# A change to a kernel

A Trainium2 kernel in raw Bass. Each change is traced through the code before it is run; then its result is given, and at the end why.

## The kernel

This version passes the check below. Parts that the changes do not touch are left out, as marked.

~~~python
import math
from contextlib import ExitStack
import numpy as np
import concourse.bass as bass
from concourse import mybir
F32 = mybir.dt.float32
F32R = mybir.dt.float32r
ALU = mybir.AluOpType
ACT = mybir.ActivationFunctionType
AX = mybir.AxisListType
P = 128
D = 512
DC = D // P
BATCH, SEQ = 2, 512
TOK = BATCH * SEQ
TT = TOK // P
QT = SEQ // P
KVH0, G0, HD0 = 8, 4, 128
SCALE0 = float(HD0) ** -0.5
WQ0, WK0, WV0, WO0 = 0, 2048, 2560, 3072
WCOLS = 5120
KVH1, G1, HD1 = 8, 4, 16
SCALE1 = 0.25
# ... lines 24 to 30 stand in the diff
INT0, INT1 = 1792, 1376
NT0 = INT0 // P
NT1 = -(-INT1 // P)
# ... lines 34 to 36 left out
DROPPED = -1.6e38
TAKEN = -3.0e38
EPS = 1e-5
SPLIT_PASSES = ((0, 0), (0, 1), (1, 0))
def build_kernel(nc, x, attn0_w, ffn0_w, mean_w, attn1_w, ffn1_w, ad_rows, quant, consts, rope0, rope1, out):
    ctx = ExitStack()
    with ctx:
        def sem(name):
            return ctx.enter_context(nc.semaphore(name))
        with nc.sbuf_tensor("XT", [P, 8192], F32R) as XT:
            pass
        XT1 = ctx.enter_context(nc.sbuf_tensor("XT1", [P, 4096], F32R))
        SG = ctx.enter_context(nc.sbuf_tensor("SG", [P, 8192], mybir.dt.bfloat16))
        AF = ctx.enter_context(nc.sbuf_tensor("AF", [P, 19300], F32))
        with nc.sbuf_tensor("AR", [P, 25600], F32R) as AR:
            pass
        AR1 = ctx.enter_context(nc.sbuf_tensor("AR1", [P, 10240], F32R))
        BF = ctx.enter_context(nc.sbuf_tensor("BF", [P, 15360], F32))
        PS = ctx.enter_context(nc.psum_tensor("PS", [P, 8, 512], F32))
        scr = nc.dram_tensor("rope_scratch", (BATCH, 5, 2, P, SEQ), F32, kind="Internal").ap()
        def f32(view):
            return view.bitcast(F32)
        y = AF[:, 0:4096].rearrange("p (t d) -> p t d", t=TT)
        ident = AF[:, 4096:4224]
# ... lines 61 to 73 left out
        base = 4608
# ... lines 75 to 107 left out
        W1 = {"q": AR1[:, 0:4096].rearrange("p (s h c k) -> p s h c k", s=2, h=4, c=DC),
              "k": AR1[:, 4096:5120].rearrange("p (s c k) -> p s c k", s=2, c=DC),
# ... lines 110 to 116 stand in the diff
        S1 = [AF[:, base:base + 8192].rearrange("p (h k) -> p h k", h=16),
# ... lines 118 to 149 stand in the diff
        s_x = sem("s_x")
        s_out = sem("s_out")
        def wait(eng, s, v):
            if isinstance(v, int) and v <= 0:
                return
            eng.wait_ge(s, v)
        def mm3(dst, lhs, rhs, n, flags=True, more=False, first=True):
# ... lines 157 to 166 left out
        def turn_pe(pe, k):
            for t in range(TT):
                pe.wait_ge(T["fed"], TT * k + t + 1)
                wait(pe, T["low"], TT * k + t - 1 if t >= 2 else TT * k)
# ... lines 171 to 173 left out
            pe.wait_ge(T["low"], TT * (k + 1))
        def turn_act(act, k):
            for t in range(TT):
                act.wait_ge(T["turned"], TT * k + t + 1)
                nc.scalar.activation(xT[:, 0, :, t * P:(t + 1) * P],
                                     PS[:, t % 2, :].rearrange("p (c k) -> p c k", c=DC),
                                     ACT.Copy).then_inc(T["high"], 1)
        def turn_dve(dve, k, t):
            dve.wait_ge(T["high"], TT * k + t + 1)
            nc.vector.tensor_tensor(xT[:, 1, :, t * P:(t + 1) * P],
                                    PS[:, t % 2, :].rearrange("p (c k) -> p c k", c=DC),
                                    f32(xT[:, 0, :, t * P:(t + 1) * P]), ALU.subtract).then_inc(T["low"], 1)
        def norm_stats(dve, k, place, t, sem_added, n_added):
            dve.wait_ge(sem_added, n_added)
            nc.vector.bn_stats(stats[:, t, :], y[:, t, :]).then_inc(N["stats"], 1)
            dve.wait_ge(N["stats"], TT * (k - 1) + place + 1)
            nc.vector.bn_aggr(mv[:, t, :], stats[:, t, :]).then_inc(N["aggr"], 1)
        def norm_dve(dve, k, turns=True, meanwhile=lambda: None):
            a, v = TT * (k - 1), 6 * (k - 1)
            dve.wait_ge(N["aggr"], a + TT)
            nc.vector.tensor_scalar(var, mv[:, :, 1], EPS, None, ALU.add).then_inc(N["var"], 1)
# ... lines 195 to 202 left out
            nc.vector.tensor_scalar(nwt, nwt, -0.5, 1.5, ALU.mult, ALU.add).then_inc(N["var"], 1)
# ... lines 204 to 206 left out
            for t in range(TT):
                nc.vector.tensor_scalar(y[:, t, :], y[:, t, :], mv[:, t, 0:1], rstd[:, t:t + 1],
                                        ALU.subtract, ALU.mult).then_inc(T["fed"], 1)
# ... lines 210 to 226 left out
        def w_piece(kind, h, layer1=False):
            if layer1:
                src, dst = w_piece(kind, h)
# ... lines 230 to 237 left out
        def split_hi(act, A, kind, g, h=0):
            src, dst = w_piece(kind, h, A is not A0)
# ... lines 240 to 250 left out
        def split_lo(pool, A, kind, g, h=0):
            src, dst = w_piece(kind, h, A is not A0)
# ... lines 253 to 256 left out
        def upcoming(g, u, last_group):
            b, j = u // QT, (u + 1) % QT
            step = 1 if j > 0 else 2
# ... lines 260 to 311 left out
        def pe_attn0(pe):
            def body(g, first, last_group):
                for u in range(NU):
# ... lines 315 to 320 left out
                    for h in range(G0):
                        dst = PS[:, h // 2, (h % 2) * 256 + lo * P:(h % 2) * 256 + 256]
# ... lines 323 to 378 left out
        def act_attn0(act):
# ... lines 380 to 397 left out
            def mean_abs(g, s):
                act.wait_ge(A0["mean_d"], 6 * g + s + 1)
                wait(act, A0["mean_sum"], 6 * (g - 1) + s + 1 + 1)
                nc.scalar.activation(mch[:, s % 2, 0, :], mch[:, s % 2, 0, :], ACT.Abs,
                                     accum_out=part[:, s:s + 1]).then_inc(A0["mean_abs"], 1)
# ... lines 403 to 417 left out
            def body(g, first, last_group):
                for u in range(NU):
# ... lines 420 to 431 left out
                    for h in range(G0):
                        sl = Sm[:, u % 2, h, k0 * P:256]
                        last = nc.scalar.activation(sl, sl, ACT.Exp, bias=negmax[:, h:h + 1], scale=SCALE0,
                                                    accum_out=rsum[:, h:h + 1])
# ... lines 436 to 455 left out
        def pool_attn0(pool):
# ... lines 457 to 459 left out
            def pnorm(n, i):
# ... lines 461 to 506 left out
        def dve_attn0(dve):
# ... lines 508 to 548 left out
            def body(g, first, last_group):
                for u in range(NU):
# ... lines 551 to 560 left out
                    src = PS[:, 0:2, :].rearrange("p a (h k) -> p (a h) k", h=2)[:, :, k0 * P:256]
# ... lines 562 to 699 left out
        def ffn_sign(act, F, j, s):
            act.wait_ge(F["d"], j + 1)
            nc.scalar.activation(raww[:, s, 0], raww[:, s, 0], ACT.Sign).then_inc(F["sign"], 1)
        def ffn_w13_hi(act, F, j, s):
            act.wait_ge(F["w"], j + 1)
            wait(act, F["gate"], 2 * (j - 1))
            nc.scalar.activation(W13[:, s, 0].rearrange("p m c k -> p (m c k)"), raww[:, s, 0, 0:1024],
                                 ACT.Copy).then_inc(F["w13_hi"], 1)
# ... lines 708 to 714 left out
        def act_ffn(act, F, nt, diff):
# ... lines 716 to 720 left out
            def w2_hi(j, s):
                wait(act, F["down"], TT * (j - 1))
                nc.scalar.activation(W2[:, s, 0], raww[:, s, 0, 1024:1536], ACT.Copy).then_inc(F["w2_hi"], 1)
            def silu(j, b, tile_scale):
                act.wait_ge(F["gate"], 2 * j + b + 1)
                wait(act, F["h"], 2 * (j - 1) + b + 1)
                nc.scalar.activation(sg[:, b], PS[:, 2 * b, :], ACT.Silu, scale=tile_scale).then_inc(F["silu"], 1)
            def h_hi(j, s, b):
                act.wait_ge(F["h"], 2 * j + b + 1)
                wait(act, F["down"], TT * (j - 1))
                nc.scalar.activation(hT[:, s, 0, b * SEQ:(b + 1) * SEQ], hh[:, b], ACT.Copy).then_inc(F["h_hi"], 1)
# ... lines 732 to 746 left out
        def dve_ffn(dve, F, nt, diff, k):
# ... lines 748 to 759 left out
            def yadd(j, t):
                dve.wait_ge(F["down"], TT * j + t + 1)
                nc.vector.tensor_tensor(y[:, t, :], PS[:, 4 + t % 4, :], y[:, t, :], ALU.add).then_inc(F["yadd"], 1)
# ... lines 763 to 777 left out
        def pe_ffn(pe, F, nt):
# ... lines 779 to 792 left out
            def body(j, s, first):
                gate(j, s, 0)
                gate(j, s, 1)
                if not first:
                    down(j - 1, 1 - s)
            tiles(pe, nt, body)
# ... lines 799 to 805 stand in the diff
        NB = 2 * TT
        TILES1 = [0, 1, 2, 3, 5, 6, 7, 4]
        def tile_of(x):
            n = x // 2
            i = TILES1[n] % QT if x < NB else 0
            return n, i, x % 2, (i + 1) * P
        def before(x):
# ... lines 813 to 818 stand in the diff
            assert NT0 % 2 == 0 and WO0 == 2 * FCOLS
            sp.wait_ge(F0["w2_lo"], NT0 - 1)
            sp.dma_start(raw[:, 0:WO0], attn1_w[:, 0:WO0]).then_inc(A1["raw_qkv"], 16)
            sp.wait_ge(F0["yadd"], TT * NT0)
# ... lines 823 to 829 stand in the diff
                sp.wait_ge(R1["lo"], r + 1)
                for s in range(2):
                    sp.dma_start(scr[b, j, s], f32(rq[:, r % 2, s, :])).then_inc(A1[f"stored{r % 2}"], 16)
# ... lines 833 to 853 stand in the diff
                b, j = r // 5, r % 5
                if j < 4:
# ... lines 856 to 864 left out
                    continue
                pe.wait_ge(A1["wv_lo"], 1)
# ... lines 867 to 885 stand in the diff
                for kb in range(i + 1):
                    tn = tcount(x, q, kb)
                    wait(pe, A1["pt"], tn - 1)
                    for h in range(G1):
# ... lines 890 to 895 left out
            def product(x, q, kb):
                n, i, hf, W = tile_of(x)
                tn = tcount(x, q, kb)
                kv = 4 * hf + q
                pe.wait_ge(A1["pt"], tn + 1)
                if kv == 0 and kb == 0:
                    pe.wait_ge(A1["vz"], n // QT + 1)
# ... lines 903 to 906 left out
            def project(n):
                pe.wait_ge(A1["wo_lo"], 1)
                pe.wait_ge(A1["o_lo"], n + 1)
                wait(pe, A1["yadd"], n)
                mm3(PS[:, 7, :], lambda a, c: OT1[:, a, c, :], lambda m, c: W1["o"][:, m, c, :], G1)\
# ... lines 912 to 917 stand in the diff
                    project((xp - 1) // 2)
                if 0 <= xp < NB and tile_of(xp)[1] > 0:
                    pe.wait_ge(A1["cut"], before(xp) + 1)
                    nc.tensor.matmul(PS[:, 7, 0:1], ones, flag_row, start=True, stop=True)\
# ... lines 922 to 934 left out
        def act_attn1(act):
            split_hi(act, A1, "o", 0)
            def swap(r):
                src = PS[:, 6 + r % 2, :]
# ... lines 939 to 941 left out
                nc.scalar.activation(qs[64:128, r % 2, :], src[0:64, :], ACT.Copy).then_inc(R1["swap"], 1)
            swap(0)
            for r in range(NI):
# ... lines 945 to 948 left out
                nc.scalar.activation(rq[:, r % 2, 0, :], rot, ACT.Copy).then_inc(R1["hi"], 1)
                t = r - 2
                if t < 0:
                    continue
# ... lines 953 to 977 stand in the diff
                n, i, hf, W = tile_of(x)
                act.wait_ge(A1["nmax"], x + 1)
                un = 4 * x + q
                if un >= 2:
                    xx, qq = (x, q - 2) if q >= 2 else (x - 1, q + 2)
                    act.wait_ge(A1["turned"], tcount(xx, qq, tile_of(xx)[1]) + 1)
                for h in range(G1):
                    hd = 4 * q + h
                    kw = {} if i > 0 else {"accum_out": rsum1[:, hd:hd + 1]}
# ... lines 987 to 1010 stand in the diff
                    n = (x - 3) // 2
                    act.wait_ge(A1["pv"], tcount(x - 1, 0, 0))
# ... lines 1013 to 1036 stand in the diff
            for k in ("k", "v", "o"):
                split_lo(pool, A1, k, 0)
            pool.wait_ge(A1["tables"], 16)
# ... lines 1040 to 1042 left out
            def norm(x, q):
                n, i, hf, W = tile_of(x)
                pool.wait_ge(A1["rinv"], 4 * x + q + 1)
# ... lines 1046 to 1068 stand in the diff
            dve.wait_ge(A1["tables"], 16)
            def cos(r):
                dve.wait_ge(R1["swap"], r + 1)
# ... lines 1072 to 1074 left out
            for r in range(NI):
# ... lines 1076 to 1079 left out
                v.tensor_tensor(rot, tcos, qs[:, r % 2, :], ALU.add).then_inc(R1["rot"], 1)
                if r + 1 < NI:
                    cos(r + 1)
                dve.wait_ge(R1["hi"], r + 1)
                v.tensor_tensor(rq[:, r % 2, 1, :], rot, f32(rq[:, r % 2, 0, :]), ALU.subtract)\
# ... lines 1085 to 1095 stand in the diff
                dve.wait_ge(A1["tiny"], tiny[0])
            def evac(x, q):
                n, i, hf, W = tile_of(x)
                if x >= 2:
                    dve.wait_ge(A1["exp"], 4 * (x - 2) + q + 1)
# ... lines 1101 to 1116 stand in the diff
                    return
                N = stat_keys(i)
                dve.wait_ge(A1["stat"], 16 * before(x) + 16)
                me, mo, ve, vo = (stat6[:, :, k] for k in (1, 4, 2, 5))
                step(v.tensor_tensor(st["msum"], me, mo, ALU.add))
# ... lines 1122 to 1130 left out
                step(v.tensor_scalar(st["step"], st["spread"], ztab[:, i - 1:i], None, ALU.mult))
                step(v.tensor_scalar(st["nslope"], st["spread"], ztab[:, 2 + i:3 + i], None, ALU.mult))
                v.scalar_tensor_tensor(st["nthr"][:, x % 2], st["msum"], -0.5, st["step"], ALU.mult, ALU.add)\
                    .then_inc(A1["thr"], 1)
            def update(x, r):
# ... lines 1136 to 1142 stand in the diff
                    step(v.tensor_tensor(st["drop"], before_a, a, ALU.subtract))
                    step(v.tensor_tensor(st["scaled"], st["step"], st["drop"], ALU.mult))
                    step(v.scalar_tensor_tensor(st["scaled"], st["nslope"], PRIOR, st["scaled"], ALU.mult, ALU.add))
                    step(v.tensor_tensor(st["square"], st["drop"], st["drop"], ALU.mult))
                    step(v.tensor_scalar(st["square"], st["square"], PRIOR, None, ALU.add))
                    step(v.reciprocal(st["square"], st["square"]))
                    step(v.tensor_tensor(st["scaled"], st["scaled"], st["square"], ALU.mult))
                    step(v.tensor_scalar(st["err"], a, aim, None, ALU.subtract))
                    step(v.tensor_tensor(st["step"], st["scaled"], st["err"], ALU.mult))
# ... lines 1152 to 1193 stand in the diff
                step(v.tensor_copy(flag_int, PS[0:1, 7, 0:1]))
                good = dve.value_load(flag_int)
# ... lines 1196 to 1202 stand in the diff
                            v.max(best[:, h, 0:8], wk)
                            dve.drain()
                            v.match_replace(wk, best[:, h, 0:8], wk, TAKEN)
# ... lines 1206 to 1212 left out
                v.tensor_copy(flag_row, flag_row).then_inc(A1["tau"], 1)
            def final(x, q):
                n, i, hf, W = tile_of(x)
                dve.wait_ge(A1["exp"], 4 * x + q + 1)
                if i > 0:
                    for h in range(4 * q, 4 * q + 4):
                        pr = P1[:, q % 2, h % 4, 0:W]
                        last = v.scalar_tensor_tensor(pr, S1[x % 2][:, h, 0:W], st["tau"][:, x % 2, h:h + 1], pr,
                                                      ALU.is_ge, ALU.mult, accum_out=rsum1[:, h:h + 1])
                    last.then_inc(A1["final"], 1)
                    dve.wait_ge(A1["final"], 4 * before(x) + q + 1)
                v.reciprocal(rinv1[:, 4 * q:4 * q + 4], rsum1[:, 4 * q:4 * q + 4]).then_inc(A1["rinv"], 1)
            for x in range(-1, NB + 2):
                xp = x - 1
# ... lines 1227 to 1250 stand in the diff
                        dve.wait_ge(A1["pv"], tcount(xp, 0, 0))
                    dve.wait_ge(A1["tiny"], 1)
                    dst = Vz.rearrange("p j (v c) -> p j v c", c=P + HD1)[:, :, :, 0:HD1]
                    src = Vc[:, b * QT:(b + 1) * QT, :].rearrange("p j (v c) -> p j v c", c=HD1)
                    v.tensor_copy(dst, src).then_inc(A1["vz"], 1)
                if topk:
                    resolve(xp)
                elif 0 <= xp < NB:
                    v.memset(st["tau"][:, xp % 2], 0.0).then_inc(A1["tau"], 1)
                for q in range(4):
                    if 0 <= xp < NB:
# ... lines 1262 to 1267 stand in the diff
        block = ctx.enter_context(nc.Block())
        @block.sync
        def _(sp):
            for t in range(TT):
                sp.dma_start(y[:, t, :], x[t * P:(t + 1) * P, :]).then_inc(s_x, 16)
            sp.dma_start(ident, consts[:, 0:128]).then_inc(s_const, 16)
            sp.dma_start(mask0, consts[:, 128:384]).then_inc(s_const, 16)
            sp.dma_start(AF[:, base + WCOLS:base + WCOLS + 1024], rope0).then_inc(s_const, 16)
            sp_attn0(sp)
            def free0(sp, slot):
                assert 2 * FCOLS <= WCOLS
                if slot == 0:
                    for k, count in (("q", G0), ("k", 1), ("v", 1), ("o", 1)):
                        sp.wait_ge(A0[f"w{k}_lo"], count * KVH0)
# ... lines 1282 to 1354 left out
def _constants():
    i = np.arange(P)
    ident = np.eye(P, dtype=np.float32)
# ... lines 1358 to 1365 stand in the diff
        return np.concatenate([np.cos(ang), np.sin(ang) * sign], axis=1).astype(np.float32)
    half0 = HD0 // 2
    f0 = (np.float32(10000.0) ** (-np.arange(half0, dtype=np.float32) / np.float32(half0))).astype(np.float32)
    f1 = (np.float32(1.0) / np.float32(10000.0) ** (np.arange(0, HD1, 2, dtype=np.float32) / np.float32(HD1)))
# ... lines 1370 to 1377 left out
    return 0.5 * (lo + hi)
def _quantiles():
# ... lines 1380 to 1387 stand in the diff
def _layout(i):
    wq, wk, wv = (_chunks(np.asarray(i[k])) for k in ("L0_attn_wq", "L0_attn_wk", "L0_attn_wv"))
    wo = np.asarray(i["L0_attn_wo"]).reshape(KVH0, G0, P, D).transpose(0, 2, 1, 3).reshape(KVH0, P, G0 * D)
# ... lines 1391 to 1397 left out
        return np.concatenate([g, u, w2.T.reshape(nt, P, D)], axis=2)
# ... lines 1399 to 1415 left out
    rows = np.broadcast_to(a("L1_ffn_ad")[None, :], (P, D))
    consts, rope0, rope1 = _constants()
# ... lines 1418 to 1432 left out
~~~

## The check

Each version is built for the chip and then run in the instruction-level simulator with its race detector on. The run must end, and the outputs must be finite and agree with the reference within bounds. A version can fail by a data race, a semaphore race, a deadlock, NaN or inf, wrong values, a read of memory that it has not written, or a refusal by the build. The simulator fills memory that was never written with NaN and refuses most reads of bytes that still belong to an earlier tile.

## Change 1, to the kernel above

~~~diff
--- before.py
+++ after.py
@@ -24,7 +24,10 @@
 TOPK = 128
 RESOLVED = P * 16
 WINDOW = 15
-AIM = TOPK - (WINDOW + 1) // 2
+SIDE = (WINDOW + 1) // 2
+AIM = TOPK
+BIG = 2.0 ** 126
+NONE = 99.0
 ROUNDS = 4
 PRIOR = 8.0
 ACC_OF = (0, 1, 0, 2)
@@ -110,7 +113,9 @@
               "v": AR1[:, 5120:6144].rearrange("p (s c k) -> p s c k", s=2, c=DC),
               "o": AR1[:, 6144:10240].rearrange("p (s h k) -> p s h k", s=2, h=4)}
         qst = XT1.rearrange("p (r h k) -> p r h k", r=2, h=16)
-        sgn = SG.rearrange("p (h k) -> p h k", h=16)
+        above = SG[:, 0:1536].rearrange("p (r k) -> p r k", r=3)
+        causal_big = SG[:, 1536:2048]
+        ident_b, big_b, negbig_b = SG[:, 2048:2176], SG[:, 2176:2304], SG[:, 2304:2432]
         kst = AR1[:, 0:4096].rearrange("p (h k) -> p h k", h=KVH1)
         OT1 = AR1[:, 4096:5120].rearrange("p (s h k) -> p s h k", s=2, h=4)
         ident_r, mask_r = AR1[:, 5120:5248], AR1[:, 5248:5376]
@@ -118,32 +123,34 @@
               BF[:, 0:8192].rearrange("p (h k) -> p h k", h=16)]
         rq = BF[:, 0:2048].bitcast(F32R).rearrange("p (r s k) -> p r s k", r=2, s=2)
         Vz = BF[:, 8192:12800].rearrange("p (j k) -> p j k", j=QT)
-        X1 = BF[:, 12800:13824].rearrange("p (r k) -> p r k", r=2)
+        work = BF[:, 12800:13312]
         o = base + 8192
         P1 = AF[:, o:o + 4096].rearrange("p (r h k) -> p r h k", r=2, h=4)
         PT1 = AF[:, o + 4096:o + 5120].rearrange("p (r k) -> p r k", r=2)
         Vc = AF[:, o + 5120:o + 6144].rearrange("p (t k) -> p t k", t=TT)
         assert o + 6144 <= 19300
-        X_even, X_odd = X1[:, 0], [X1[:, 1], AF[:, o + 5120:o + 5632]]
+        bigs = AF[:, base + WCOLS + 1280:base + WCOLS + 1920]
         small = BF[:, 13824:15360]
         names16 = ("nslope", "step", "drop", "scaled", "square", "err", "spread", "msum", "mdiff", "vsum")
         st = {n: small[:, 16 * k:16 * k + 16] for k, n in enumerate(names16)}
         o = 16 * len(names16)
         acc = small[:, o:o + 48].rearrange("p (r h) -> p r h", r=3)
         o += 48
+        st["thr"] = small[:, o:o + 16]
+        o += 16
         for n in ("nthr", "rmax", "nmax", "tau"):
             st[n] = small[:, o:o + 32].rearrange("p (r h) -> p r h", r=2)
             o += 32
         stat6 = small[:, o:o + 96].rearrange("p (h s) -> p h s", h=16)
         ztab = small[:, o + 96:o + 102]
-        iota16 = small[:, o + 104:o + 120]
-        best = small[:, o + 128:o + 384].rearrange("p (h s) -> p h s", h=16)
-        hit = small[:, o + 384:o + 640].rearrange("p (h s) -> p h s", h=16)[:, :, 0:WINDOW]
-        val = small[:, o + 640:o + 896].rearrange("p (h s) -> p h s", h=16)[:, :, 0:WINDOW]
-        flag_row = small[:, o + 896:o + 897]
-        flag_int = small[0:1, o + 897:o + 898].bitcast(mybir.dt.int32)
-        assert o + 898 <= 1280
-        junk = [AF[:, base + 14336:base + 14592].bitcast(mybir.dt.bfloat16), small[:, 1280:1536].bitcast(mybir.dt.bfloat16)]
+        at_tau, at_gap = small[:, o + 102:o + 118], small[:, o + 118:o + 134]
+        flag_row = small[:, o + 134:o + 135]
+        flag_int = small[0:1, o + 135:o + 136].bitcast(mybir.dt.int32)
+        o += 136
+        best, hit, val, gap = (small[:, o + 256 * k:o + 256 * k + 256].rearrange("p (h s) -> p h s", h=16) for k in range(4))
+        o += 1024
+        assert o <= 1536
+        junk = [AF[:, base + 14336:base + 14592].bitcast(mybir.dt.bfloat16), BF[:, 13312:13568].bitcast(mybir.dt.bfloat16)]
         rsum1, rinv1 = AF[:, 4528:4544], AF[:, 4544:4560]
         s_const = sem("s_const")
         s_ready = sem("s_ready")
@@ -799,7 +806,7 @@
             down(nt - 1, (nt - 1) % 2)
         A1 = names("a1", "raw_qkv", "raw_wo", "wq_hi", "wq_lo", "wk_hi", "wk_lo", "wv_hi", "wv_lo", "wo_hi", "wo_lo",
                    "tables", "vproj", "v", "vz", "stored0", "stored1", "kst", "qst0", "qst1", "mask", "mask_r",
-                   "scores", "evac", "tiny", "stat", "nmax", "thr", "acc", "cut", "below", "below_odd", "pick", "tau",
+                   "ring_full", "ring_free", "kneg", "above", "tiny", "stat", "nmax", "thr", "acc", "cut", "tau",
                    "flag_ps", "exp", "final", "rinv", "pnorm", "turned", "pt", "pv", "o_hi", "o_lo", "yproj", "yadd")
         R1 = names("r1", "proj", "swap", "cos", "sin", "rot", "hi", "lo")
         NI = 5 * BATCH
@@ -813,6 +820,12 @@
             return sum(1 for v in range(x) if tile_of(v)[1] > 0)
         def stat_keys(i):
             return P * min(i, 2)
+        def scored(x, h):
+            return 16 * x + 32 * before(x - 1) + h
+        def listed(x, h, side):
+            return 16 * min(x + 2, NB) + 32 * before(x) + 2 * h + side
+        def keys_read(x):
+            return (listed(x, 15, 1) if tile_of(x)[1] > 0 else scored(x, 15)) + 1
         def tcount(x, q, kb):
             return sum(4 * (tile_of(v)[1] + 1) for v in range(x)) + q * (tile_of(x)[1] + 1) + kb
         def sp_attn1(sp):
@@ -823,7 +836,9 @@
             sp.dma_start(raw[:, WO0:WCOLS], attn1_w[:, WO0:WCOLS]).then_inc(A1["raw_wo"], 16)
             sp.dma_start(AF[:, rope1_at:rope1_at + 1024], rope1).then_inc(A1["tables"], 16)
             sp.dma_start(ztab, quant[:, 0:6]).then_inc(A1["mask"], 16)
-            sp.dma_start(iota16, quant[:, 8:24]).then_inc(A1["mask"], 16)
+            sp.dma_start(at_tau, quant[:, 8:24]).then_inc(A1["mask"], 16)
+            sp.dma_start(at_gap, quant[:, 24:40]).then_inc(A1["mask"], 16)
+            sp.dma_start(bigs, consts[:, 896:1536]).then_inc(A1["mask"], 16)
             sp.dma_start(mask0[:, 0:P], consts[:, 768:896]).then_inc(A1["mask"], 16)
             for r in range(NI):
                 b, j = r // 5, r % 5
@@ -833,21 +848,22 @@
             sp.wait_ge(A1["v"], TT)
             for s in range(2):
                 sp.wait_ge(A1[f"stored{s}"], 16 * NI)
-            for n in range(TT):
-                b, i = n // QT, tile_of(2 * n)[1]
+            for x in range(NB):
+                n, i, hf, W = tile_of(x)
+                b = n // QT
+                if x >= 2:
+                    sp.wait_ge(A1["ring_full"], keys_read(x - 2))
                 if n % QT == 0:
-                    if b > 0:
-                        sp.wait_ge(A1["scores"], QT * 32)
-                    for a, s in enumerate((0, 1, 0)):
-                        src = scr[b, 4, s].rearrange("(c h) t -> c h t", c=HD1)
-                        sp.dma_start(f32(kst[a * HD1:(a + 1) * HD1]), src).then_inc(A1["kst"], 16)
-                for x in (2 * n, 2 * n + 1):
-                    if x >= 2:
-                        sp.wait_ge(A1["scores"], 16 * (x - 1))
+                    for low in (0, 64):
+                        for a, s in enumerate((0, 1, 0)):
+                            src = scr[b, 4, s].rearrange("(c h) t -> c h t", c=HD1)
+                            sp.dma_start(f32(kst[low + a * HD1:low + (a + 1) * HD1, 4 * hf:4 * hf + 4]),
+                                         src[:, 4 * hf:4 * hf + 4]).then_inc(A1["kst"], 16)
+                for low in (0, 64):
                     for j in range(2):
                         for a, s in enumerate((0, 0, 1)):
-                            src = scr[b, 2 * (x % 2) + j, s].rearrange("(c h) t -> c h t", c=HD1)
-                            sp.dma_start(f32(qst[a * HD1:(a + 1) * HD1, x % 2, 8 * j:8 * j + 8]),
+                            src = scr[b, 2 * hf + j, s].rearrange("(c h) t -> c h t", c=HD1)
+                            sp.dma_start(f32(qst[low + a * HD1:low + (a + 1) * HD1, x % 2, 8 * j:8 * j + 8]),
                                          src[:, :, i * P:(i + 1) * P]).then_inc(A1[f"qst{x % 2}"], 16)
         def pe_attn1(pe):
             for r in range(NI):
@@ -867,19 +883,37 @@
                 wait(pe, A1["v"], t - 1)
                 mm3(PS[:, 4 + t % 2, 0:P], lambda a, c: xT[:, a, c, t * P:(t + 1) * P],
                     lambda m, c: W1["v"][:, m, c, :], DC).then_inc(A1["vproj"], 1)
-            pe.wait_ge(A1["mask_r"], 2)
+            pe.wait_ge(A1["mask_r"], 6)
+            def keys_in(x):
+                return 96 * sum(1 for v in range(x + 1) if tile_of(v)[0] % QT == 0)
+            def slot(k):
+                wait(pe, A1["ring_free"], k - 3)
+                return PS[:, k % 4]
             def scores(x, q):
                 n, i, hf, W = tile_of(x)
                 if q == 0:
-                    pe.wait_ge(A1["kst"], 48 * (n // QT + 1))
-                    pe.wait_ge(A1[f"qst{x % 2}"], 16 * 6 * (x // 2 + 1))
-                for h in range(G1):
-                    head = hf * 16 + 4 * q + h
-                    wait(pe, A1["evac"], 16 * x + 4 * q + h - 3)
-                    nc.tensor.matmul(PS[:, h, 0:W], qst[0:48, x % 2, 4 * q + h, :], kst[0:48, head // G1, 0:W],
+                    pe.wait_ge(A1["kst"], keys_in(x))
+                    pe.wait_ge(A1[f"qst{x % 2}"], 16 * 12 * (x // 2 + 1))
+                for h in range(4 * q, 4 * q + 4):
+                    dst = slot(scored(x, h))
+                    nc.tensor.matmul(dst[:, 0:W], qst[0:48, x % 2, h, :], kst[0:48, 4 * hf + h // G1, 0:W],
                                      start=True, stop=False)
-                    nc.tensor.matmul(PS[:, h, W - P:W], ident_r, mask_r, start=False, stop=True)\
-                        .then_inc(A1["scores"], 1)
+                    nc.tensor.matmul(dst[:, W - P:W], ident_r, mask_r, start=False, stop=True)\
+                        .then_inc(A1["ring_full"], 1)
+            def lists(x, h):
+                n, i, hf, W = tile_of(x)
+                q, k = qst[:, x % 2, h, :], kst[:, 4 * hf + h // G1, 0:W]
+                mark = above[:, h % 3, 0:W]
+                pe.wait_ge(A1["above"], 16 * before(x) + h + 1)
+                dst = slot(listed(x, h, 0))
+                nc.tensor.matmul(dst[:, 0:W], ident_b, causal_big[:, SEQ - W:SEQ], start=True, stop=False)
+                nc.tensor.matmul(dst[:, 0:W], negbig_b, mark, start=False, stop=False)
+                nc.tensor.matmul(dst[:, 0:W], q[0:48], k[0:48], start=False, stop=True).then_inc(A1["ring_full"], 1)
+                if h % 8 == 0:
+                    pe.wait_ge(A1["kneg"], 2 * (n // QT) + hf + 1)
+                dst = slot(listed(x, h, 1))
+                nc.tensor.matmul(dst[:, 0:W], big_b, mark, start=True, stop=False)
+                nc.tensor.matmul(dst[:, 0:W], q[64:112], k[64:112], start=False, stop=True).then_inc(A1["ring_full"], 1)
             def values(x, q):
                 n, i, hf, W = tile_of(x)
                 pe.wait_ge(A1["pnorm"], 4 * x + q + 1)
@@ -912,6 +946,9 @@
                     .then_inc(A1["yproj"], 1)
             for x in range(-1, NB + 2):
                 xp = x - 1
+                if 0 <= xp < NB and tile_of(xp)[1] > 0:
+                    for h in range(16):
+                        lists(xp, h)
                 if x + 1 < NB:
                     scores(x + 1, 0)
                 if xp >= 1 and (xp - 1) % 2:
@@ -953,25 +990,20 @@
                 act.wait_ge(A1["vproj"], t + 1)
                 nc.scalar.activation(Vc[:, t, :], PS[:, 4 + t % 2, 0:P], ACT.Copy).then_inc(A1["v"], 1)
             act.wait_ge(A1["vproj"], TT)
-            act.wait_ge(A1["mask"], 48)
+            act.wait_ge(A1["mask"], 80)
             nc.scalar.activation(ident_r, ident, ACT.Copy).then_inc(A1["mask_r"], 1)
             nc.scalar.activation(mask_r, mask0[:, 0:P], ACT.Copy).then_inc(A1["mask_r"], 1)
-            def count(x, r, heads=range(16)):
+            nc.scalar.activation(ident_b, ident, ACT.Copy).then_inc(A1["mask_r"], 1)
+            nc.scalar.activation(causal_big, bigs[:, 0:SEQ], ACT.Copy).then_inc(A1["mask_r"], 1)
+            nc.scalar.activation(big_b, bigs[:, SEQ:SEQ + P], ACT.Copy).then_inc(A1["mask_r"], 1)
+            nc.scalar.activation(negbig_b, bigs[:, SEQ:SEQ + P], ACT.Copy, scale=-1.0).then_inc(A1["mask_r"], 1)
+            def count(x, r):
                 n, i, hf, W = tile_of(x)
                 act.wait_ge(A1["thr"], ROUNDS * before(x) + r + 1)
-                first = 16 * (ROUNDS * before(x) + r)
-                for h in heads:
-                    if r < ROUNDS - 1:
-                        wait(act, A1["acc"], first + h - 1)
-                        place = junk[h % 2]
-                    else:
-                        k = 8 * (before(x) - 1) + h // 2
-                        if h % 2 == 0:
-                            wait(act, A1["below"], k + 1)
-                        else:
-                            wait(act, A1["below_odd"], 2 * k + 1)
-                        place = sgn[:, h, :]
-                    nc.scalar.activation(place[:, 0:W], S1[x % 2][:, h, 0:W], ACT.Sign,
+                first = 16 * ((ROUNDS - 1) * before(x) + r)
+                for h in range(16):
+                    wait(act, A1["acc"], first + h - 1)
+                    nc.scalar.activation(junk[h % 2][:, 0:W], S1[x % 2][:, h, 0:W], ACT.Sign,
                                          bias=st["nthr"][:, x % 2, h:h + 1],
                                          accum_out=acc[:, ACC_OF[r], h:h + 1]).then_inc(A1["acc"], 1)
             def exp(x, q):
@@ -987,24 +1019,15 @@
                     last = nc.scalar.activation(P1[:, q % 2, h, 0:W], S1[x % 2][:, hd, 0:W], ACT.Exp,
                                                 bias=st["nmax"][:, x % 2, hd:hd + 1], scale=SCALE1, **kw)
                 last.then_inc(A1["exp"], 1)
-            def pt(x, q, between=lambda: None):
+            def pt(x, q):
                 for kb in range(tile_of(x)[1] + 1):
-                    if kb > 0:
-                        between()
                     tn = tcount(x, q, kb)
                     act.wait_ge(A1["turned"], tn + 1)
                     wait(act, A1["pv"], tn - 1)
                     nc.scalar.activation(PT1[:, tn % 2, :], PS[:, 4 + tn % 2, :], ACT.Copy).then_inc(A1["pt"], 1)
             for x in range(0, NB + 2):
                 xp = x - 1
-                search = x < NB and tile_of(x)[1] > 0
-                counted = 0
-                def last_round(heads=1):
-                    nonlocal counted
-                    if search:
-                        upto = min(counted + heads, 16)
-                        count(x, ROUNDS - 1, range(counted, upto))
-                        counted = upto
+                search, shown = x < NB and tile_of(x)[1] > 0, 0 <= xp < NB
                 if search:
                     count(x, 0)
                 if x >= 3 and x % 2:
@@ -1013,24 +1036,22 @@
                     wait(act, A1["yproj"], n)
                     nc.scalar.activation(OT1[:, 0], PS[:, 6, :].rearrange("p (h k) -> p h k", h=4), ACT.Copy)\
                         .then_inc(A1["o_hi"], 1)
+                if shown:
+                    exp(xp, 0)
                 if search:
-                    for r in range(1, ROUNDS - 1):
-                        count(x, r)
-                if 0 <= xp < NB:
-                    exp(xp, 0)
+                    count(x, 1)
+                if shown:
                     exp(xp, 1)
-                    last_round(6)
+                if search:
+                    count(x, 2)
+                if shown:
                     act.wait_ge(A1["tau"], xp + 1)
-                    pt(xp, 0, last_round)
+                    pt(xp, 0)
                     exp(xp, 2)
-                    last_round()
-                    pt(xp, 1, last_round)
+                    pt(xp, 1)
                     exp(xp, 3)
-                    last_round()
-                    pt(xp, 2, last_round)
-                    last_round(2)
-                    pt(xp, 3, last_round)
-                last_round(16)
+                    pt(xp, 2)
+                    pt(xp, 3)
         def pool_attn1(pool):
             for h in range(4):
                 split_lo(pool, A1, "q", 0, h)
@@ -1046,23 +1067,17 @@
                 sl = P1[:, q % 2, :, 0:W]
                 nc.gpsimd.tensor_tensor(sl, sl, rinv1[:, 4 * q:4 * q + 4].unsqueeze(2).to_broadcast([P, G1, W]),
                                         ALU.mult).then_inc(A1["pnorm"], 1)
-            def below(x, pair):
-                n, i, hf, W = tile_of(x)
-                h, k = 2 * pair + 1, 8 * before(x) + pair
-                dst = X_odd[pair % 2][:, 0:W]
-                pool.wait_ge(A1["vz"], 1)
-                wait(pool, A1["pick"], 6 * (k - 1))
-                pool.wait_ge(A1["acc"], 16 * (ROUNDS * before(x) + ROUNDS - 1) + h + 1)
-                nc.gpsimd.tensor_scalar(dst, sgn[:, h, 0:W], 0.0, DROPPED, ALU.max, ALU.mult)\
-                    .then_inc(A1["below_odd"], 1)
-                pool.wait_ge(A1["below_odd"], 2 * k + 1)
-                nc.gpsimd.tensor_tensor(dst, dst, S1[x % 2][:, h, 0:W], ALU.add).then_inc(A1["below_odd"], 1)
+            def negate(b, hf):
+                k = kst[64:112, 4 * hf:4 * hf + 4]
+                pool.wait_ge(A1["kst"], 96 * (2 * b + hf + 1))
+                nc.gpsimd.tensor_scalar(k, f32(k), -1.0, None, ALU.mult).then_inc(A1["kneg"], 1)
+            negate(0, 0)
+            negate(0, 1)
             for x in range(NB):
-                if tile_of(x)[1] > 0:
-                    for pair in range(8):
-                        below(x, pair)
                 for q in range(4):
                     norm(x, q)
+                if x in (2 * QT - 2, 2 * QT - 1):
+                    negate(1, x % 2)
         def dve_attn1(dve):
             v = nc.vector
             nc.vector.memset(Vz, 0.0).then_inc(A1["tiny"], 1)
@@ -1085,11 +1100,12 @@
                     .then_inc(R1["lo"], 1)
             dve.wait_ge(A1["v"], TT)
             dve.wait_ge(A1["wo_lo"], 1)
-            dve.wait_ge(A1["mask"], 48)
-            dve.wait_ge(A1["mask_r"], 2)
+            dve.wait_ge(A1["mask"], 80)
+            dve.wait_ge(A1["mask_r"], 6)
             for s in range(2):
                 dve.wait_ge(A1[f"stored{s}"], 16 * NI)
-            tiny = [1]
+            v.memset(gap, 1.0).then_inc(A1["tiny"], 1)
+            tiny = [2]
             def step(ins):
                 ins.then_inc(A1["tiny"], 1)
                 tiny[0] += 1
@@ -1101,16 +1117,17 @@
                     if tile_of(x - 2)[1] > 0:
                         dve.wait_ge(A1["final"], 4 * before(x - 2) + q + 1)
                 for h in range(4 * q, 4 * q + 4):
-                    dve.wait_ge(A1["scores"], 16 * x + h + 1)
-                    v.tensor_scalar(S1[x % 2][:, h, 0:W], PS[:, h % 4, 0:W], 0.0, TAKEN, ALU.add, ALU.max,
-                                    accum_out=st["rmax"][:, x % 2, h:h + 1]).then_inc(A1["evac"], 1)
+                    k = scored(x, h)
+                    dve.wait_ge(A1["ring_full"], k + 1)
+                    v.tensor_scalar(S1[x % 2][:, h, 0:W], PS[:, k % 4, 0:W], 0.0, TAKEN, ALU.add, ALU.max,
+                                    accum_out=st["rmax"][:, x % 2, h:h + 1]).then_inc(A1["ring_free"], 1)
                 if i > 0:
                     for h in range(4 * q, 4 * q + 4):
-                        dve.wait_ge(A1["evac"], 16 * x + h + 1)
+                        dve.wait_ge(A1["ring_free"], scored(x, h) + 1)
                         v.bn_stats(stat6[:, h, :], S1[x % 2][:, h, 0:stat_keys(i)]).then_inc(A1["stat"], 1)
             def start(x):
                 n, i, hf, W = tile_of(x)
-                dve.wait_ge(A1["evac"], 16 * x + 16)
+                dve.wait_ge(A1["ring_free"], scored(x, 15) + 1)
                 v.tensor_scalar(st["nmax"][:, x % 2], st["rmax"][:, x % 2], -SCALE1, None, ALU.mult)\
                     .then_inc(A1["nmax"], 1)
                 if i == 0:
@@ -1136,7 +1153,7 @@
                 n, i, hf, W = tile_of(x)
                 aim = 2.0 * AIM - W
                 a, before_a, t = acc[:, ACC_OF[r]], acc[:, ACC_OF[r - 1]], st["nthr"][:, x % 2]
-                dve.wait_ge(A1["acc"], 16 * (ROUNDS * before(x) + r + 1))
+                dve.wait_ge(A1["acc"], 16 * ((ROUNDS - 1) * before(x) + r + 1))
                 if r < 2:
                     step(v.scalar_tensor_tensor(st["step"], a, aim, st["nslope"], ALU.subtract, ALU.mult))
                 else:
@@ -1152,42 +1169,38 @@
                     step(v.tensor_tensor(st["err"], st["err"], st["err"], ALU.mult))
                     step(v.scalar_tensor_tensor(st["step"], st["err"], (WINDOW - 1.0) ** 2 + 1, st["step"],
                                                 ALU.is_gt, ALU.mult))
-                v.tensor_tensor(t, t, st["step"], ALU.add).then_inc(A1["thr"], 1)
-            def pick(x, pair):
+                if r < 2:
+                    v.tensor_tensor(t, t, st["step"], ALU.add).then_inc(A1["thr"], 1)
+                else:
+                    v.scalar_tensor_tensor(st["thr"], t, -1.0, st["step"], ALU.mult, ALU.subtract).then_inc(A1["thr"], 1)
+            def mark(x, h):
                 n, i, hf, W = tile_of(x)
-                even, odd = X_even[:, 0:W], X_odd[pair % 2][:, 0:W]
-                h, k = 2 * pair, 8 * before(x) + pair
-                wait(dve, A1["pick"], 6 * k - 1)
-                dve.wait_ge(A1["acc"], 16 * (ROUNDS * before(x) + ROUNDS - 1) + h + 1)
-                v.scalar_tensor_tensor(even, sgn[:, h, 0:W], DROPPED, S1[x % 2][:, h, 0:W],
-                                       ALU.mult, ALU.min).then_inc(A1["below"], 1)
-                dve.wait_ge(A1["below"], k + 1)
-                v.max(best[:, h, 0:8], even).then_inc(A1["pick"], 1)
-                dve.wait_ge(A1["below_odd"], 2 * k + 2)
-                v.max(best[:, h + 1, 0:8], odd).then_inc(A1["pick"], 1)
-                dve.wait_ge(A1["pick"], 6 * k + 1)
-                v.match_replace(even, best[:, h, 0:8], even, TAKEN).then_inc(A1["pick"], 1)
-                dve.wait_ge(A1["pick"], 6 * k + 2)
-                v.match_replace(odd, best[:, h + 1, 0:8], odd, TAKEN).then_inc(A1["pick"], 1)
-                dve.wait_ge(A1["pick"], 6 * k + 3)
-                v.max(best[:, h, 8:16], even).then_inc(A1["pick"], 1)
-                dve.wait_ge(A1["pick"], 6 * k + 4)
-                v.max(best[:, h + 1, 8:16], odd).then_inc(A1["pick"], 1)
+                if h == 0:
+                    dve.wait_ge(A1["thr"], ROUNDS * (before(x) + 1))
+                v.tensor_scalar(above[:, h % 3, 0:W], S1[x % 2][:, h, 0:W], st["thr"][:, h:h + 1], -1.0,
+                                ALU.is_ge, ALU.add, accum_out=acc[:, 2, h:h + 1]).then_inc(A1["above"], 1)
+            def pick(x, h):
+                W = tile_of(x)[3]
+                for side in range(2):
+                    k = listed(x, h, side)
+                    dve.wait_ge(A1["ring_full"], k + 1)
+                    v.max(best[:, h, SIDE * side:SIDE * side + SIDE], PS[:, k % 4, 0:W]).then_inc(A1["ring_free"], 1)
             def cut(x):
                 n, i, hf, W = tile_of(x)
-                missing, after = rsum1, rsum1
-                wait(dve, A1["pnorm"], 4 * x)
-                dve.wait_ge(A1["acc"], 16 * ROUNDS * (before(x) + 1))
-                step(v.tensor_scalar(missing, acc[:, ACC_OF[3]], -0.5, TOPK - W / 2.0, ALU.mult, ALU.add))
-                step(v.tensor_tensor(hit, iota16.unsqueeze(1).to_broadcast([P, 16, 16])[:, :, 0:WINDOW],
-                                     missing.unsqueeze(2).to_broadcast([P, 16, 16])[:, :, 0:WINDOW], ALU.is_equal))
-                dve.wait_ge(A1["pick"], 6 * (8 * before(x) + 8))
-                step(v.tensor_tensor(val, hit, best[:, :, 0:WINDOW], ALU.mult))
-                step(v.tensor_reduce(st["tau"][:, x % 2], val, AX.X, ALU.add))
-                step(v.tensor_tensor(val, hit, best[:, :, 1:WINDOW + 1], ALU.mult))
-                step(v.tensor_reduce(after, val, AX.X, ALU.add))
-                step(v.tensor_tensor(after, after, st["tau"][:, x % 2], ALU.is_lt))
-                v.tensor_reduce(flag_row, after, AX.X, ALU.add).then_inc(A1["cut"], 1)
+                missing, below, over = st["square"], st["err"], st["scaled"]
+                rows = missing.unsqueeze(2).to_broadcast([P, 16, 16])
+                dve.wait_ge(A1["above"], 16 * (before(x) + 1))
+                step(v.tensor_scalar(missing, acc[:, 2], -1.0, float(TOPK - W), ALU.mult, ALU.add))
+                step(v.tensor_tensor(hit, at_tau.unsqueeze(1).to_broadcast([P, 16, 16]), rows, ALU.is_equal))
+                dve.wait_ge(A1["ring_free"], listed(x, 15, 1) + 1)
+                step(v.tensor_tensor(val, hit, best, ALU.mult))
+                step(v.tensor_reduce(below, val[:, :, 0:SIDE], AX.X, ALU.add))
+                step(v.tensor_reduce(over, val[:, :, SIDE:2 * SIDE], AX.X, ALU.add))
+                step(v.tensor_tensor(st["tau"][:, x % 2], below, over, ALU.subtract))
+                step(v.tensor_tensor(gap[:, :, 0:WINDOW], best[:, :, 0:WINDOW], best[:, :, 1:WINDOW + 1], ALU.is_gt))
+                step(v.tensor_tensor(hit, at_gap.unsqueeze(1).to_broadcast([P, 16, 16]), rows, ALU.is_equal))
+                step(v.tensor_tensor(val, hit, gap, ALU.mult))
+                v.tensor_reduce(flag_row, val.rearrange("p h s -> p (h s)"), AX.X, ALU.add).then_inc(A1["cut"], 1)
             def resolve(x):
                 n, i, hf, W = tile_of(x)
                 dve.wait_ge(A1["flag_ps"], before(x) + 1)
@@ -1196,7 +1209,7 @@
                 with dve.If(good != RESOLVED):
                     dve.wait_ge(A1["exp"], 4 * x + 2)
                     for h in range(16):
-                        row, wk = S1[x % 2][:, h, 0:W], X_even[:, 0:W]
+                        row, wk = S1[x % 2][:, h, 0:W], work[:, 0:W]
                         v.tensor_copy(wk, row)
                         dve.drain()
                         with dve.Fori(0, TOPK // 8):
@@ -1227,24 +1240,27 @@
                 topk = 0 <= xp < NB and tile_of(xp)[1] > 0
                 done = (x - 3) // 2 if x >= 3 and x % 2 else -1
                 search = 0 <= x < NB and tile_of(x)[1] > 0
-                for pair in range(8):
+                if topk:
+                    mark(xp, 0)
+                    mark(xp, 1)
+                for h in range(16):
                     if topk:
-                        pick(xp, pair)
-                    if search and pair in (2, 5):
-                        update(x, (pair - 2) // 3)
-                    if done >= 0 and pair == 3:
+                        if h + 2 < 16:
+                            mark(xp, h + 2)
+                        pick(xp, h)
+                    if search and h in (6, 14):
+                        update(x, (h - 6) // 8)
+                    if done >= 0 and h == 7:
                         dve.wait_ge(A1["o_hi"], done + 1)
                         v.tensor_tensor(OT1[:, 1], PS[:, 6, :].rearrange("p (h k) -> p h k", h=4), f32(OT1[:, 0]),
                                         ALU.subtract).then_inc(A1["o_lo"], 1)
-                    if done >= 0 and pair == 7:
+                    if done >= 0 and h == 15:
                         dve.wait_ge(A1["yproj"], done + 1)
                         t = TILES1[done]
                         v.tensor_tensor(y[:, t, :], PS[:, 7, :], y[:, t, :], ALU.add).then_inc(A1["yadd"], 1)
                         norm_stats(dve, 3, done, t, A1["yadd"], done + 1)
                 if topk:
                     cut(xp)
-                if search:
-                    update(x, 2)
                 if 0 <= xp < NB and xp % (2 * QT) == 0:
                     b = xp // (2 * QT)
                     if b > 0:
@@ -1262,6 +1278,8 @@
                         final(xp, q)
                     if x + 1 < NB:
                         evac(x + 1, q)
+                    if search and q == 2:
+                        update(x, 2)
                 if x + 1 < NB:
                     start(x + 1)
         CONST_DMAS = 3
@@ -1358,8 +1376,10 @@
     neg = np.float32(NEG)
     prev = np.where(i[None, :] > i[:, None], np.float32(0), neg)
     diag = np.where(i[None, :] <= i[:, None], np.float32(0), neg)
+    causal = np.concatenate([np.zeros((P, 384), np.float32), diag], axis=1)
     consts = np.concatenate([ident, prev, diag, np.zeros((P, 384), np.float32),
-                             np.maximum(diag, np.float32(DROPPED))], axis=1).astype(np.float32)
+                             np.maximum(diag, np.float32(DROPPED)),
+                             np.where(causal < 0, -2 * BIG, -BIG), BIG * ident], axis=1).astype(np.float32)
     def table(inv_freq, freq_of_row):
         ang = np.arange(SEQ, dtype=np.float32)[None, :] * inv_freq[freq_of_row][:, None]
         sign = np.where(np.arange(P) < 64, np.float32(-1), np.float32(1))[:, None]
@@ -1380,8 +1400,11 @@
     q = np.arange(P)[:, None] + P * np.arange(1, QT)[None, :] + 1.0
     z = np.vectorize(_normal_quantile)(1.0 - AIM / q)
     slope = 0.25 * np.sqrt(2 * np.pi) * np.exp(z * z / 2) / q
-    one_to_16 = np.broadcast_to(np.arange(1.0, 17.0), (P, 16))
-    return np.concatenate([-0.5 * z, -slope, np.zeros((P, 2)), one_to_16], axis=1).astype(np.float32)
+    j = np.arange(SIDE)
+    at_tau = np.concatenate([np.where(j < SIDE - 1, j + 1, NONE), -j])
+    at_gap = np.concatenate([np.where(j < SIDE - 1, j + 1, NONE), np.where(j < SIDE - 1, -1 - j, 0)])
+    where = np.broadcast_to(np.concatenate([at_tau, at_gap]), (P, 4 * SIDE))
+    return np.concatenate([-0.5 * z, -slope, np.zeros((P, 2)), where], axis=1).astype(np.float32)
 def _chunks(w):
     n = w.shape[1] // P
     return w.reshape(DC, P, n, P).transpose(2, 1, 0, 3)
~~~

### Trace

1. Hunks in order.
 - Constants: `SIDE` = 8, `AIM` = 128, `BIG` = 2^126.
 - Views: `above`, `causal_big`, `ident_b`, `big_b`, `negbig_b` in SG; `work` in BF; `bigs` in AF; `thr`, `at_tau`, `at_gap`, `best`, `hit`, `val`, `gap` in `small`; `junk[1]` moves.
 - Semaphores: `ring_full`, `ring_free`, `kneg`, `above` replace `scores`, `evac`, `below`, `below_odd`, `pick`.
 - Index helpers: `scored`, `listed`, `keys_read`.
 - SP: two more `mask` DMAs; `kst` loaded per half `hf` and at partitions 0 and 64; `qst` loaded twice.
 - PE: ring over PSUM banks 0-3, new `lists`.
 - ACT: four more copies, three count rounds, new order.
 - Pool: `below` goes, `negate` comes.
 - DVE: `mark`, a new `pick`, `cut` and `update` order.
 - Host: wider `consts` and `quant`.

2. Space in `small`: 10·16 = 160, +48 = 208, +16 = 224, +4·32 = 352, +136 = 488, +1024 = 1512, and 1512 ≤ 1536. `work` ends at 13312, where `junk[1]` starts; `junk[1]` ends at 13568, before `small` at 13824. SG views end at 2432 of 8192. These fit.

3. Host widths. `consts` is 128 + 128 + 128 + 384 + 128 = 896, then 512 + 128 gives 1536, which matches `consts[:, 896:1536]`. `quant` is 3 + 3 + 2 + 32 = 40, which matches `quant[:, 24:40]`. The declarations of these inputs are left out.

4. Does staging `bigs` collide with scores? It occupies AF 11008 to 11648, inside `S1[0]` (4608 to 12800). DVE waits `mask_r` >= 6 before the first `evac`, and the six ACT copies follow `act.wait_ge(A1["mask"], 80)`. The `mask` DMAs are ztab, at_tau, at_gap, bigs and mask0, five of 16 = 80, so this wait takes the full total. The overlap with `S1[0]` closes; the rope temporaries are left out.

5. Ring numbering. At x = -1 PE runs `scores(0)` with k = 0 to 15. At x = 0 it runs `scores(1)`, k = 16 to 31. At x = 1 it runs `scores(2)`: 32 + 32·before(1) = 32. Tile 2 has i = 1, so at x = 3 `lists(2)` starts at `listed(2,0,0)` = 16·4 = 64, after scores 0 to 3; `scores(4)` starts at 64 + 32·before(3) = 96. At x = 16, `lists(15)` is skipped because i = 0. `lists(13)` at x = 14 uses 16·15 + 32·11 = 592, and `scored(15,0)` = 240 + 32·12 = 624 follows. `slot(k)` waits `ring_free` >= k - 3, which is the release of k - 4, the same bank. DVE consumes in the same order: picks for xp, then `evac(x+1)`.

6. `mark` and `above` reuse. `mark(x,h)` overwrites row h%3, read by the lists of h-3. In the loop `mark(h+2)` comes after `pick(h-1)`, and `pick(h-1)` waited for both `ring_full` counts of that head, so PE has finished reading. `mark(xp,0)` of the next tile follows all picks of the last one. This closes.

7. Values in `lists`. All terms stay within 2^127, which is finite in fp32 and bf16. The first matmul of each group covers 0:W with `start=True`. `max` has one PSUM input and an SBUF output, which the VectorE access rules allow. `gap[:, :, 15]` is initialised by `memset(gap, 1.0)`.

8. `negate` on Pool reads and writes SBUF partitions 64 to 111, with no PSUM operand. `lists` waits `kneg` >= 2·(n//QT) + hf + 1; the increments arrive in the order (0,0), (0,1), (1,0), (1,1), so the order matches. What does `negate(0, 0)` rest on? `pool.wait_ge(A1["kst"], 96)`, so the count needs tracing.

9. The `kst` semaphore. SP's loop at x = 0 has n = 0, hf = 0: two `low` by three `a` DMAs fill kst heads 0:4, each `.then_inc(A1["kst"], 16)`, for 96. Twelve qst DMAs on `qst0` follow. At x = 1, n = 0 again and hf = 1. The guard is `if x >= 2:`, so there is no wait. Six more DMAs fill heads 4:8 on the same `kst`, for a possible 192. All twelve can be in flight.

10. The waiters. PE at `scores(0, 0)` runs `pe.wait_ge(A1["kst"], keys_in(0))`, and `keys_in(0)` counts v = 0 only: 96. Can a different set of increments meet it? Yes: for example five complete x = 0 DMAs and one of x = 1 also give 96, and so do partial engine increments of several. The Trainium skill (DMA: Bandwidth & Descriptors) states that completion is not FIFO per issuing engine, and that two in-flight DMAs sharing one semaphore can let a wait pass before the earlier one has fully landed. Issue order on SP is therefore no closure.

11. Is there another edge that orders it? PE also waits `qst0` >= 192, for x = 0's qst DMAs, but that wait comes after the one on `kst` and does not decide which increments met it. SP has no wait between x = 0's DMAs and x = 1's. Pool's `negate(0, 0)` waits the same 96, with the same exposure. Before the change the three kst DMAs were all loaded together and waited on at their full 48, the next batch being held back by `sp.wait_ge(A1["scores"], QT * 32)`. The split by `hf` created this partial wait. `qst0`/`qst1` and `stored0`/`stored1` have a semaphore per parity; `kst` has none.

12. Batch 1 for comparison. x = 8 needs `ring_full` >= `keys_read(6)` and adds 96, to 288. x = 9 first waits `keys_read(7)` = 16·9 + 32·5 + 32 = 336, which includes `scores(8)` (k = 16·8 + 32·before(7) = 288 to 303). Those passed `kst` >= 288, so x = 9's increments are ordered after that PE wait. The overwrite also follows PE's last read of the same half. The PE path holds here; the fault is at x = 0 and x = 1.

13. Remaining places. ACT's `exp(xp,0)`, `count(x,1)`, `exp(xp,1)`, `count(x,2)` match `update(x,0)` at h = 6, `update(x,1)` at h = 14 and `update(x,2)` after `evac(x+1,2)`. `thr` gets one from `start` and three from `update`, four per tile, and `mark` waits ROUNDS·(before+1). `acc` gets 48 per tile, as `(ROUNDS - 1)` says. `mark` writes `acc[:, 2]`, and the next `update(x,1)` for which ACT fills that row follows the `thr` of `update(x,0)`. Could this ACT write meet `cut` of xp, which reads `acc[:, 2]` later? `ACC_OF` = (0, 1, 0, 2), and rounds 0 to 2 use rows 0, 1, 0, so row 2 belongs to `mark` alone. No cycle appears in the printed lines.

14. Weighing. The one fault found is the wait for 96 on `kst` while twelve DMAs on that semaphore are unordered. It lies in the program's structure on every schedule and is met at the first attention tile of layer 1. A stale kst read would be its consequence, but the ambiguous wait itself is what a check of semaphores would name first. The forecast is a semaphore race at `kst`.

Verdict before the run: it fails with a semaphore race (chance of passing: 8 in 100).

### Result

The version failed with a semaphore race.

~~~text
SemaphoreRace: SP (I-262) increments semaphore 206:a1_kst from 96 to 112 and is not ordered after PE (I-3201)'s wait for it >= 96, which can be met by SP (I-244) (incremented it to 16), SP (I-245) (incremented it to 32), SP (I-246) (incremented it to 48), SP (I-247) (incremented it to 64), SP (I-248) (incremented it to 80), SP (I-249) (incremented it to 96) and also by SP (I-245) (incremented it to 32), SP (I-246) (incremented it to 48), SP (I-247) (incremented it to 64), SP (I-248) (incremented it to 80), SP (I-249) (incremented it to 96) and this update: on hardware the wait may pass after either.
~~~

## Trying a fix

Steps 9 to 11 hold. I-244 to I-249 are the six `kst` loads of x = 0, twelve `qst0` loads follow, and I-262 is the first load of x = 1, raising 206:a1_kst from 96 to 112 beside I-3201's wait. A repair needs one count per half, for PE and Pool alike.

~~~diff
--- before.py
+++ after.py
@@ -806,5 +806,5 @@
             down(nt - 1, (nt - 1) % 2)
         A1 = names("a1", "raw_qkv", "raw_wo", "wq_hi", "wq_lo", "wk_hi", "wk_lo", "wv_hi", "wv_lo", "wo_hi", "wo_lo",
-                   "tables", "vproj", "v", "vz", "stored0", "stored1", "kst", "qst0", "qst1", "mask", "mask_r",
+                   "tables", "vproj", "v", "vz", "stored0", "stored1", "kst0", "kst1", "qst0", "qst1", "mask", "mask_r",
                    "ring_full", "ring_free", "kneg", "above", "tiny", "stat", "nmax", "thr", "acc", "cut", "tau",
                    "flag_ps", "exp", "final", "rinv", "pnorm", "turned", "pt", "pv", "o_hi", "o_lo", "yproj", "yadd")
@@ -859,5 +859,5 @@
                             src = scr[b, 4, s].rearrange("(c h) t -> c h t", c=HD1)
                             sp.dma_start(f32(kst[low + a * HD1:low + (a + 1) * HD1, 4 * hf:4 * hf + 4]),
-                                         src[:, 4 * hf:4 * hf + 4]).then_inc(A1["kst"], 16)
+                                         src[:, 4 * hf:4 * hf + 4]).then_inc(A1[f"kst{hf}"], 16)
                 for low in (0, 64):
                     for j in range(2):
@@ -885,6 +885,4 @@
                     lambda m, c: W1["v"][:, m, c, :], DC).then_inc(A1["vproj"], 1)
             pe.wait_ge(A1["mask_r"], 6)
-            def keys_in(x):
-                return 96 * sum(1 for v in range(x + 1) if tile_of(v)[0] % QT == 0)
             def slot(k):
                 wait(pe, A1["ring_free"], k - 3)
@@ -893,5 +891,5 @@
                 n, i, hf, W = tile_of(x)
                 if q == 0:
-                    pe.wait_ge(A1["kst"], keys_in(x))
+                    pe.wait_ge(A1[f"kst{hf}"], 96 * (n // QT + 1))
                     pe.wait_ge(A1[f"qst{x % 2}"], 16 * 12 * (x // 2 + 1))
                 for h in range(4 * q, 4 * q + 4):
@@ -1070,5 +1068,5 @@
             def negate(b, hf):
                 k = kst[64:112, 4 * hf:4 * hf + 4]
-                pool.wait_ge(A1["kst"], 96 * (2 * b + hf + 1))
+                pool.wait_ge(A1[f"kst{hf}"], 96 * (b + 1))
                 nc.gpsimd.tensor_scalar(k, f32(k), -1.0, None, ALU.mult).then_inc(A1["kneg"], 1)
             negate(0, 0)
~~~

Each half now reaches 96, then 192. Its second six loads follow `ring_full` at `keys_read(6)` or `keys_read(7)`, which PE reaches only after its own `kst` wait and after `kneg`, hence after Pool's wait too. The change dropped five semaphores and added four, so one more restores the earlier total. The remaining risk is a second fault behind the first, likeliest in the ring, `bigs` over left-out views, or the selection values. A pass is the likelier outcome. Chance of passing: 77 in 100.

The patched version failed with a data race.

~~~text
RaceCondition: Serialization hazard (Pool instruction with Q7 core 0 reading SBUF partitions 64-79 then Pool instruction with Q7 core 4 reading SBUF partitions 64-79): the earlier instruction is Pool instruction #392 and engine Pool is only synchronized with Pool instructions through #389 when the current instruction issues; two Q7 cores both reading, or both writing, the same 16 SBUF partitions at the same time can corrupt data and hang the Pool engine (seen on trn2 hardware). Make the Pool engine wait for the earlier instruction's completion before it issues the current one.
Earlier instruction:
[cut]
~~~

### A second try, on top of the first

The first fault is gone: the message names no `kst` semaphore, and another fault that it hid shows. Q7 cores count from the operand's start partition. `negate` starts at 64, so core 0 takes 64-79; `norm` starts at 0, so core 4 takes them. `norm(0, 0)` waits only for `rinv`, which nothing orders after `kneg`. Instruction #392 is therefore likely a first `negate`, with Pool synchronized only through #389; the rest of the message is cut. The change's `negate` set it off. The reverse slip stands in the loop: `negate(1, x % 2)` follows `norm(x, 3)` with only a `kst` wait, and that does not cover `pnorm`. Pool has to wait for each `negate` after it, and for the 4·(x+1) norms before batch 1's. Waits on existing counts suffice, and the operands keep their places.

~~~diff
--- before.py
+++ after.py
@@ -1070,4 +1070,5 @@
                 pool.wait_ge(A1[f"kst{hf}"], 96 * (b + 1))
                 nc.gpsimd.tensor_scalar(k, f32(k), -1.0, None, ALU.mult).then_inc(A1["kneg"], 1)
+                pool.wait_ge(A1["kneg"], 2 * b + hf + 1)
             negate(0, 0)
             negate(0, 1)
@@ -1076,4 +1077,5 @@
                     norm(x, q)
                 if x in (2 * QT - 2, 2 * QT - 1):
+                    pool.wait_ge(A1["pnorm"], 4 * (x + 1))
                     negate(1, x % 2)
         def dve_attn1(dve):
~~~

`kneg` is 1 to 4 after the four calls, and `pnorm` is 28 after x = 6 and 32 after x = 7, so each wait is met by Pool work already issued and adds no cycle. Before `negate(0, 0)`, the `kst0` wait hangs on the stored rotations, which likely cover the earlier Pool work, since no earlier report came. Left are faults not reached yet: the first `lists`, the ring and the numerics. Chance of passing: 76 in 100.

The patched version passed the check.

The run confirms that both faults are gone; nothing was run on a chip. The patch cures them. The `kneg` and `pnorm` waits came as one try, so neither is proven alone. The wait between the first two `negate` calls is more than this hazard needs, since both start at partition 64. `norm` and `negate` can no longer overlap. Naming #392 and having `kst0` cover earlier Pool work were guesses at left-out lines.

## Why change 1 failed

The deciding rule is in the Trainium skill (DMA: Bandwidth & Descriptors): completion is not FIFO per issuing engine, and in-flight DMAs on one semaphore can fill each other's count. Before the change each batch was waited on whole, and the `scores` wait held back the next.

The second fault follows another rule, which its message states: two Q7 cores must not both read, or both write, the same 16 partitions at the same time. Before the change the printed Pool work of this loop, `below` and `norm`, started at partition 0, so each core kept its own partitions.

On a chip the first fault could let Pool negate key rows that have not landed, and the second could corrupt data or hang Pool (not run).

The trace in hindsight. Steps 9 to 11 decided the first fault, and step 10's example is the message's alternative set.

Step 8 cleared `negate` by its memory and its count order and did not ask which cores serve partitions 64 to 111. That is the second fault, which step 14's "The one fault found" missed.

Step 13 is false in "the next `update(x,1)` for which ACT fills that row": ACT's three rounds fill rows 0, 1, 0 and never row 2, as the same step says later.

Step 12 clears only PE in batch 1. Pool's wait for 288 is safe as well: the x = 9 increments come after PE's own wait for that count, hence after the increments it counts. Step 4 left the rope temporaries open; the patched version's pass reports nothing there.

To carry over. When a DMA batch that was waited on whole is split into parts with separate waits, check that each increment of the next part on the same semaphore is ordered after each waiter's lower count has passed, or after the increments which that count is meant to cover; where it is ordered after neither, a partial count does not identify which part landed. When a Pool instruction with a new start partition joins others, check also whether different Q7 cores then serve the same partitions, and where they do, have Pool wait between those instructions.
